# A change to a kernel

A Trainium2 kernel in Tile for eight cores. Each change is traced through the code before it is run; then its result is given, and at the end why.

## The inputs

From the reference program:

~~~python
kernel_name = 'mk_sandwich_d1_jaxref_r4_703b8e'
~~~

The reference program's inputs, by name, type and shape, before any split over the cores:

~~~text
L0_attn_u: bfloat16 [8, 2048, 256]
L0_attn_A_log: bfloat16 [64]
L0_attn_D: bfloat16 [256]
L0_attn_C_re: bfloat16 [256, 64]
L0_attn_C_im: bfloat16 [256, 64]
L0_attn_log_dt: bfloat16 [256]
L0_ffn_Wg: bfloat16 [8, 256]
L0_ffn_bg: bfloat16 [8]
L0_ffn_w1: bfloat16 [8, 512, 256]
L0_ffn_w2: bfloat16 [8, 256, 256]
~~~

## The kernel

This version passes the check below.

~~~python
import numpy as np
import concourse.bass as bass
import concourse.tile as tile
from concourse import mybir
F32 = mybir.dt.float32
F16 = mybir.dt.float16
BF16 = mybir.dt.bfloat16
ALU = mybir.AluOpType
ACTF = mybir.ActivationFunctionType
AX = mybir.AxisListType
PSUM = bass.MemoryType.PSUM
DRAM = bass.MemoryType.DRAM
GROUPS = [list(range(8))]
P = 128
NCH = 16
MC = 32
NS = 64
EPS = 1e-5
def input_shard_spec():
    ax = ("core_a", "core_b", "hbm")
    return {
        "L0_attn_u": (ax, None, None),
        "L0_attn_D": (ax,),
        "L0_attn_C_re": (ax, None),
        "L0_attn_log_dt": (ax,),
        "L0_ffn_w1": (ax, None, None),
        "L0_ffn_w2": (ax, None, None),
    }
def kernel(tc, ins, outs):
    nc = tc.nc
    out = outs[0]
    u = ins["L0_attn_u"]
    V, S, G, T = nc.vector, nc.scalar, nc.gpsimd, nc.tensor
    from contextlib import ExitStack
    with ExitStack() as es:
        cp = es.enter_context(tc.tile_pool(name="const", bufs=1))
        big = es.enter_context(tc.tile_pool(name="big", bufs=1))
        sm = es.enter_context(tc.tile_pool(name="small", bufs=3))
        wk = es.enter_context(tc.tile_pool(name="work", bufs=3))
        cvs = ExitStack()
        cv = cvs.enter_context(tc.tile_pool(name="conv", bufs=1))
        CW = 128 + 255 + 129 + 1 + 128 + 256
        cst = np.zeros((P, CW), np.float16)
        cst[:, 0:128] = np.eye(P)
        cst[np.arange(P), 128 + 127 - np.arange(P)] = 1.0
        cst[:, 383:512] = np.arange(129)[None, :]
        cst[:, 512] = -(127.0 - np.arange(P))
        cst[0, 513] = 1.0
        cst[0, 641 : 641 + 64] = 1.0
        cst[0, 641 + 128 + 64 : 641 + 256] = 1.0
        cst_t = nc.inline_tensor(cst, name="c_all")
        c16 = cp.tile([P, CW], F16, name="c16")
        xt = big.tile([P, NCH, 256], BF16, name="xt")
        prow = cp.tile([1, 128], BF16, name="prow")
        cd = cp.tile([MC, 2, NS], BF16, name="cd")
        S.dma_start(out=prow[:, 0:64], in_=ins["L0_attn_A_log"][:].rearrange("(o m) -> o m", o=1))
        S.dma_start(out=prow[:, 64:96], in_=ins["L0_attn_log_dt"][:].rearrange("(o m) -> o m", o=1))
        nc.sync.dma_start(out=xt[:, 0:4, :], in_=u[0, 0:512, :].rearrange("(c p) d -> p c d", p=P))
        G.dma_start(out=c16[:], in_=cst_t[:, :])
        S.dma_start(
            out=cd[:], in_=ins["L0_attn_C_re"][:, :].unsqueeze(1).to_broadcast([MC, 2, NS])
        )
        S.dma_start(out=prow[:, 96:128], in_=ins["L0_attn_D"][:].rearrange("(o m) -> o m", o=1))
        for g in range(1, 4):
            nc.sync.dma_start(
                out=xt[:, 4 * g : 4 * g + 4, :],
                in_=u[0, 512 * g : 512 * (g + 1), :].rearrange("(c p) d -> p c d", p=P),
            )
        w1n = cp.tile([P, 4, 256], BF16, name="w1n")
        nc.sync.dma_start(out=w1n[:], in_=ins["L0_ffn_w1"][0].rearrange("(b p) d -> p b d", p=P))
        w2n = cp.tile([P, 2, 256], BF16, name="w2n")
        nc.sync.dma_start(out=w2n[:], in_=ins["L0_ffn_w2"][0].rearrange("(b p) k -> p b k", p=P))
        wgn = cp.tile([8, 256], BF16, name="wgn")
        nc.sync.dma_start(out=wgn[:], in_=ins["L0_ffn_Wg"][:, :])
        bgb = cp.tile([P, 8], BF16, name="bgb")
        nc.sync.dma_start(out=bgb[:], in_=ins["L0_ffn_bg"][:].partition_broadcast(P))
        S.preload_act_table_set("natural_log_exp_and_others")
        idh = c16[:, 0:128]
        jbig = c16[:, 128:383]
        iota = c16[:, 383:512]
        row0 = c16[0:1, 513:641]
        half = [c16[0:1, 641:769], c16[0:1, 769:897]]
        eps_t = cp.tile([P, 1], F32, name="eps_t")
        V.memset(eps_t[:], EPS)
        ones = cp.tile([1, P], BF16, name="ones")
        V.memset(ones[:], 1.0)
        E1 = cv.tile([P, 16, 2, P], F16, name="E1")
        Gz = cv.tile([P, 16, 2, P], F16, name="Gz")
        AQ = cv.tile([P, 16, 8, 16], F32, name="AQ")
        aq = cv.tile([P, 16], F32, name="aq")
        um = cv.tile([P, 8, 17, MC], F16, name="um")
        T0 = cv.tile([P, MC, P], F16, name="T0")
        cnz = cv.tile([P, 16, 2], F16, name="cnz")
        V.memset(um[:, :, 0, :], 0.0)
        V.memset(E1[:, :, 0, 64:128], 0.0)
        V.memset(E1[:, :, 1, 0:64], 0.0)
        V.memset(Gz[64:128, :, 0, :], 0.0)
        V.memset(Gz[0:64, :, 1, :], 0.0)
        V.memset(AQ[:, :, :, 0:1], 0.0)
        V.memset(cnz[:], 0.0)
        def ln_consts(stats, n, want_nmr=True):
            sme = sm.tile([P, n], F32, name="sme")
            V.tensor_tensor(sme[:], stats[:, :, 1], stats[:, :, 4], op=ALU.add)
            dme = sm.tile([P, n], F32, name="dme")
            V.tensor_tensor(dme[:], stats[:, :, 1], stats[:, :, 4], op=ALU.subtract)
            vs = sm.tile([P, n], F32, name="vs")
            V.tensor_tensor(vs[:], stats[:, :, 2], stats[:, :, 5], op=ALU.add)
            d2 = sm.tile([P, n], F32, name="d2")
            V.scalar_tensor_tensor(d2[:], dme[:], 0.25, dme[:], op0=ALU.mult, op1=ALU.mult)
            var = sm.tile([P, n], F32, name="var")
            V.scalar_tensor_tensor(var[:], vs[:], 1.0 / 256, d2[:], op0=ALU.mult, op1=ALU.add)
            return sme, var
        def rstd_act(var, n):
            lv = sm.tile([P, n], F32, name="lv")
            S.activation(lv[:], var[:], ACTF.Ln, bias=eps_t[:])
            rs = sm.tile([P, n], F32, name="rs")
            S.activation(rs[:], lv[:], ACTF.Exp, scale=-0.5)
            return rs
        MAGIC = float(0x5F3759DF)
        def rstd_dve(var, n):
            v = sm.tile([P, n], F32, name="nv")
            V.tensor_scalar(v[:], var[:], EPS, None, op0=ALU.add)
            y = sm.tile([P, n], F32, name="ny")
            V.tensor_scalar(
                y[:].bitcast(mybir.dt.int32), v[:].bitcast(mybir.dt.int32), -0.5, MAGIC, op0=ALU.mult, op1=ALU.add
            )
            for _ in range(3):
                a = sm.tile([P, n], F32, name="na")
                V.scalar_tensor_tensor(a[:], y[:], -0.5, y[:], op0=ALU.mult, op1=ALU.mult)
                b = sm.tile([P, n], F32, name="nb")
                V.tensor_tensor(b[:], a[:], v[:], op=ALU.mult)
                y2 = sm.tile([P, n], F32, name="ny")
                V.scalar_tensor_tensor(y2[:], b[:], 1.5, y[:], op0=ALU.add, op1=ALU.mult)
                y = y2
            return y
        def neg_mean_rstd(sme, rs, n):
            nm = sm.tile([P, n], F32, name="nm")
            V.scalar_tensor_tensor(nm[:], sme[:], -0.5, rs[:], op0=ALU.mult, op1=ALU.mult)
            return nm
        ENG = mybir.EngineType
        ms = tc.manual_schedule(engines={ENG.PE, ENG.Activation, ENG.DVE})
        ms.__enter__()
        kp = cvs.enter_context(tc.tile_pool(name="kprep", bufs=1))
        kps_ = ExitStack()
        kpp = kps_.enter_context(tc.tile_pool(name="kps", bufs=1, space=PSUM))
        tpp = kps_.enter_context(tc.tile_pool(name="tpp", bufs=3, space=PSUM))
        pp = kpp.tile([P, 160], F32, name="pp")
        T.matmul(pp[:, 0:96], ones[:], prow[:, 0:96], start=True, stop=True)
        T.matmul(pp[0:64, 96:97], prow[:, 0:64], ones[:, 0:1], start=True, stop=True)
        T.matmul(pp[64:128, 96:97], prow[:, 0:64], ones[:, 0:1], start=True, stop=True)
        for h in range(2):
            T.matmul(
                pp[:, 97:113], half[h], prow[:, 64:96].rearrange("p (q h) -> p h q", h=2)[:, h, :],
                start=(h == 0), stop=(h == 1),
            )
        ep = kp.tile([P, 113], F32, name="ep")
        S.activation(ep[:], pp[:, 0:113], ACTF.Exp)
        lamb, dtb, lamc, dtp = ep[:, 0:64], ep[:, 64:96], ep[:, 96:97], ep[:, 97:113]
        neg = kp.tile([P, 1], F32, name="neg")
        G.tensor_copy(neg[:], c16[:, 512:513])
        idb = cp.tile([P, P], BF16, name="idb")
        G.tensor_copy(idb[:], idh)
        cwp = kpp.tile([P, MC + 16], BF16, name="cwp")
        ctp = cwp[:, 0:MC]
        T.transpose(ctp, cd[:].rearrange("m h n -> m (h n)"), idb[0:MC, 0:MC])
        nld = kp.tile([P, 16], F32, name="nld")
        Z = kp.tile([P, 16, 129], F32, name="Z")
        W = kp.tile([P, 16, 2, NS], F32, name="W")
        xs = cv.tile([P, 8, NCH, MC], F16, name="xs")
        wall = big.tile([P, 8, 1536], BF16, name="wall")
        wsrc = big.tile([P, 1536], BF16, name="wsrc")
        wps = kpp.tile([P, 12, P], BF16, name="wps")
        EX = kp.tile([P, 16, 129], F16, name="EX")
        kth = kp.tile([P, MC], F16, name="kth")
        wgT = cp.tile([P, 2, 8], F16, name="wgT")
        wgp = cwp[:, MC:].rearrange("p (h e) -> p h e", h=2)
        rs_, nm_, sv = {}, {}, {}
        def ln1_stats(g):
            st = sm.tile([P, 4, 6], F32, name="st1")
            for k in range(4):
                V.bn_stats(st[:, k, :], xt[:, 4 * g + k, :])
            sv[g] = ln_consts(st, 4)
        def ln1_rstd(g):
            rs_[g] = rstd_act(sv[g][1], 4)
        def ln1_nm(g):
            nm_[g] = neg_mean_rstd(sv[g][0], rs_[g], 4)
        def ln1_norm(g, k, eng):
            c = 4 * g + k
            dst = xs[:, :, c, :]
            src = xt[:, c, :].rearrange("p (s m) -> p s m", s=8)
            if eng == 0:
                V.tensor_scalar(dst, src, rs_[g][:, k : k + 1], nm_[g][:, k : k + 1], op0=ALU.mult, op1=ALU.add)
            else:
                S.activation(dst, src, ACTF.Identity, scale=rs_[g][:, k : k + 1], bias=nm_[g][:, k : k + 1])
        ln1_stats(0)
        ln1_rstd(0)
        V.tensor_scalar(nld[:], dtp, lamc, -1.0, op0=ALU.mult, op1=ALU.mult)
        G.tensor_tensor(
            Z[:],
            nld[:].unsqueeze(2).to_broadcast([P, 16, 129]),
            iota.unsqueeze(1).to_broadcast([P, 16, 129]),
            op=ALU.mult,
        )
        S.activation(aq[:], nld[:], ACTF.Exp, scale=128.0)
        ctv = ctp.rearrange("p (q h) -> p q h", h=2)
        V.tensor_copy(cnz[0:64, :, 0], ctv[0:64, :, 0])
        V.tensor_copy(cnz[64:128, :, 1], ctv[64:128, :, 1])
        ln1_stats(1)
        ln1_rstd(1)
        ln1_nm(0)
        ln1_norm(0, 0, 0)
        ln1_norm(0, 1, 0)
        ln1_norm(0, 2, 1)
        ln1_norm(0, 3, 1)
        G.tensor_tensor(
            W[:].rearrange("p q h n -> p (q h) n"),
            dtb.unsqueeze(2).to_broadcast([P, MC, NS]),
            lamb.unsqueeze(1).to_broadcast([P, MC, NS]),
            op=ALU.mult,
        )
        for h in range(2):
            for b in range(4):
                T.transpose(wps[:, 4 * h + b, :], w1n[:, b, 128 * h : 128 * h + 128], idb[:])
        for kb in range(2):
            for b in range(2):
                T.transpose(wps[:, 8 + 2 * kb + b, :], w2n[:, b, 128 * kb : 128 * kb + 128], idb[:])
        for h in range(2):
            T.transpose(wgp[:, h, :], wgn[:, 128 * h : 128 * h + 128], idb[0:8, 0:8])
        ln1_stats(2)
        ln1_rstd(2)
        ln1_nm(1)
        ln1_norm(1, 0, 0)
        ln1_norm(1, 1, 0)
        ln1_norm(1, 2, 1)
        ln1_norm(1, 3, 1)
        S.activation(EX[:, 0:8, :], Z[:, 0:8, :], ACTF.Exp)
        ln1_stats(3)
        ln1_rstd(3)
        ln1_nm(2)
        ln1_norm(2, 0, 0)
        ln1_norm(2, 1, 0)
        ln1_norm(2, 2, 0)
        ln1_norm(2, 3, 1)
        S.activation(EX[:, 8:16, :], Z[:, 8:16, :], ACTF.Exp)
        ln1_nm(3)
        ln1_norm(3, 0, 0)
        ln1_norm(3, 1, 0)
        ln1_norm(3, 2, 0)
        ln1_norm(3, 3, 1)
        kps = pp[:, 128:160]
        T.matmul(kps, row0, prow[:, 96:128], start=True, stop=False)
        for q in range(16):
            T.matmul(kps[:, 2 * q : 2 * q + 2], EX[:, q, 0:128], cnz[:, q, :], start=False, stop=(q == 15))
        V.tensor_copy(kth[:], kps)
        V.tensor_copy(wgT[:], wgp)
        S.activation(wsrc[:], wps[:].rearrange("p a b -> p (a b)"), ACTF.Copy)
        S.activation(E1[:, :, 0, 0:64], W[:, :, 0, :], ACTF.Exp, scale=neg[:])
        S.activation(E1[:, :, 1, 64:128], W[:, :, 1, :], ACTF.Exp, scale=neg[:])
        with tc.collective(replica_groups=GROUPS, shared_outs=[um[:], wall[:]], sems=2) as cx:
            i1 = cx.remote_dma_broadcast_einops(
                um[:, :, 1:17, :], xs[:], remote_sem=cx.sems[0], rearrange="R p S c m -> S p R c m"
            )
            i2 = cx.remote_dma_broadcast_einops(
                wall[:], wsrc[:], remote_sem=cx.sems[1], repeat="R p f -> S p R f"
            )
            cx.wait_inc(cx.sems[0], i1, acquire=[um[:]])
            cx.wait_inc(cx.sems[1], i2, acquire=[wall[:]])
        for q in range(16):
            G.tensor_copy(AQ[:, q, :, 1:16], aq[:, q : q + 1].unsqueeze(2).to_broadcast([P, 8, 15]))
        G.tensor_tensor(
            Gz[64:128, :, 1, :], EX[64:128, :, 1:129], cnz[64:128, :, 1:2].to_broadcast([64, 16, P]), op=ALU.mult
        )
        for ib in range(8):
            tps0 = tpp.tile([P, 16, MC], F32, name="tps0")
            for ii in range(16):
                i = 16 * ib + ii
                T.matmul(tps0[:, ii, :], jbig[:, 127 - i : 255 - i], kth[:], start=True, stop=True)
            dst = T0[:, :, 16 * ib : 16 * ib + 16].rearrange("p m i -> p i m")
            if ib % 2 == 0:
                V.tensor_copy(dst, tps0[:])
            else:
                S.activation(dst, tps0[:], ACTF.Copy)
            if ib == 4:
                V.tensor_tensor(
                    Gz[0:64, :, 0, :], EX[0:64, :, 1:129], cnz[0:64, :, 0:1].to_broadcast([64, 16, P]), op=ALU.mult
                )
        kps_.close()
        ys = cv.tile([P, 2, 8, 8, MC], F16, name="ys")
        yr = big.tile([P, 2, 8, 8, MC], F16, name="yr")
        with tc.tile_pool(name="vps", bufs=2, space=PSUM) as vpp, tc.tile_pool(name="yps", bufs=5, space=PSUM) as ypp:
            vt, yt, xt_ = {}, {}, {}
            def conv_v(g):
                vt[g] = vpp.tile([P, 4, P], F32, name="vp")
                for k in range(4):
                    q = 4 * g + k
                    for h in range(2):
                        T.matmul(
                            vt[g][:, k, :], E1[:, q, h, :], um[:, :, 0:16, 2 * q + h], start=(h == 0), stop=(h == 1)
                        )
            def conv_scan(g):
                sx = xt_[g] = wk.tile([P, 4, P], F16, name="sx")
                V.tensor_tensor_scan(
                    sx[:].rearrange("p k t -> p (k t)"),
                    AQ[:, 4 * g : 4 * g + 4].rearrange("p k b c -> p (k b c)"),
                    vt[g][:].rearrange("p k t -> p (k t)"),
                    0.0,
                    op0=ALU.mult,
                    op1=ALU.add,
                )
            def conv_y(g):
                for j in range(2):
                    yp = ypp.tile([P, 4, P], F32, name="yp")
                    for kk in range(4):
                        q, h = 4 * g + 2 * j + kk // 2, kk % 2
                        T.matmul(yp[:, kk, :], T0[:, 2 * q + h, :], um[:, :, 1:17, 2 * q + h], start=True, stop=False)
                        T.matmul(yp[:, kk, :], Gz[:, q, h, :], xt_[g][:, q - 4 * g, :], start=False, stop=True)
                    m0 = 8 * g + 4 * j
                    for cf in range(2):
                        dst = ys[:, cf, :, :, m0 : m0 + 4].rearrange("p b c m -> p m b c")
                        ysrc = yp[:].rearrange("p m (b f c) -> p m b f c", b=8, f=2)[:, :, :, cf, :]
                        if j == 0 or g < 2 or cf == 0:
                            S.activation(dst, ysrc, ACTF.Copy)
                        else:
                            V.tensor_copy(dst, ysrc)
            conv_v(0)
            conv_scan(0)
            conv_v(1)
            conv_scan(1)
            conv_y(0)
            conv_v(2)
            conv_scan(2)
            conv_y(1)
            conv_v(3)
            conv_scan(3)
            conv_y(2)
            conv_y(3)
            with tc.collective(replica_groups=GROUPS, shared_outs=[yr[:]], sems=2) as cx:
                inc = [
                    cx.remote_dma_broadcast_einops(
                        yr[:, pc], ys[:, pc], remote_sem=cx.sems[pc], rearrange="R p S c m -> S p R c m"
                    )
                    for pc in range(2)
                ]
                for pc in range(2):
                    cx.wait_inc(cx.sems[pc], inc[pc], acquire=[yr[:, pc]])
        cvs.close()
        late = es.enter_context(tc.tile_pool(name="late", bufs=1))
        t1 = late.tile([P, NCH, 256], F32, name="t1")
        xT = late.tile([P, 2, 2048], F16, name="xT")
        mine = late.tile([P, NCH, 256], BF16, name="mine")
        cres = cp.tile([P, NCH], F32, name="cres")
        ce = cp.tile([P, NCH, 8], F32, name="ce")
        mh = cp.tile([P, 16], F32, name="mh")
        G.memset(mh[:], -0.5)
        rk = cp.tile([P, 8], F32, name="rk")
        V.tensor_scalar(rk[:], iota[:, 0:8], -1.0, 8.0, op0=ALU.mult, op1=ALU.add)
        evp = es.enter_context(tc.tile_pool(name="evp", bufs=2))
        hps = es.enter_context(tc.tile_pool(name="hps", bufs=2, space=PSUM))
        ops_ = es.enter_context(tc.tile_pool(name="ops", bufs=2, space=PSUM))
        tps = es.enter_context(tc.tile_pool(name="tps", bufs=1, space=PSUM))
        def stats_(src, n, fast=False):
            st = sm.tile([P, n, 6], F32, name="st%d" % n)
            for k in range(n):
                V.bn_stats(st[:, k, :], src(k))
                yield
            dme = sm.tile([P, n], F32, name="dme%d" % n)
            V.tensor_tensor(dme[:], st[:, :, 1], st[:, :, 4], op=ALU.subtract)
            vs = sm.tile([P, n], F32, name="vs%d" % n)
            V.scalar_tensor_tensor(vs[:], st[:, :, 2], 256.0 * EPS, st[:, :, 5], op0=ALU.add, op1=ALU.add)
            sme = sm.tile([P, n], F32, name="sme%d" % n)
            V.tensor_tensor(sme[:], st[:, :, 1], st[:, :, 4], op=ALU.add)
            yield
            d2 = sm.tile([P, n], F32, name="d2%d" % n)
            V.scalar_tensor_tensor(d2[:], dme[:], 0.25, dme[:], op0=ALU.mult, op1=ALU.mult)
            yield
            var = sm.tile([P, n], F32, name="var%d" % n)
            V.scalar_tensor_tensor(var[:], vs[:], 1.0 / 256, d2[:], op0=ALU.mult, op1=ALU.add)
            rs = sm.tile([P, n], F32, name="rs%d" % n)
            G.tensor_tensor(rs[:], var[:], mh[:, 0:n], op=ALU.pow)
            for _ in range(0 if fast else 4):
                yield
            return sme, rs
        busy = []
        def stage(c0, n, fast):
            fh = c0 // 8
            sme, rs = yield from stats_(lambda k: yr[:, fh, :, (c0 + k) % 8, :], n, fast)
            for k in range(n):
                c = c0 + k
                V.scalar_tensor_tensor(
                    t1[:, c, :].rearrange("p (r m) -> p r m", r=8),
                    yr[:, fh, :, c % 8, :],
                    rs[:, k : k + 1],
                    xt[:, c, :].rearrange("p (r m) -> p r m", r=8),
                    op0=ALU.mult,
                    op1=ALU.add,
                )
                yield
            V.scalar_tensor_tensor(cres[:, c0 : c0 + n], sme[:], -0.5, rs[:], op0=ALU.mult, op1=ALU.mult)
            sme, rs = yield from stats_(lambda k: t1[:, c0 + k, :], n, fast)
            nm = neg_mean_rstd(sme, rs, n)
            yield
            xn = wk.tile([P, 4, 256], F16, name="xn")
            for k in range(n):
                if fast and k % 2:
                    V.tensor_scalar(
                        xn[:, k, :], t1[:, c0 + k, :], rs[:, k : k + 1], nm[:, k : k + 1], op0=ALU.mult, op1=ALU.add
                    )
                else:
                    S.activation(
                        xn[:, k, :], t1[:, c0 + k, :], ACTF.Identity, scale=rs[:, k : k + 1], bias=nm[:, k : k + 1]
                    )
                yield
            for _ in range(3):
                yield
            while busy:
                yield
            busy.append(c0)
            tp = tps.tile([P, 2, 512], F16, name="tp")
            for k in range(n):
                for h in range(2):
                    T.transpose(tp[:, h, 128 * k : 128 * k + 128], xn[:, k, 128 * h : 128 * h + 128], idh)
            for _ in range(3):
                yield
            for h in range(2):
                dst = xT[:, h, 128 * c0 : 128 * (c0 + n)]
                if fast and h:
                    V.tensor_copy(dst, tp[:, h, 0 : 128 * n])
                else:
                    S.activation(dst, tp[:, h, 0 : 128 * n], ACTF.Copy)
                yield
            for _ in range(2):
                yield
            lg = tps.tile([P, 4, 8], F32, name="lg")
            for k in range(n):
                for h in range(2):
                    T.matmul(
                        lg[:, k, :], xT[:, h, 128 * (c0 + k) : 128 * (c0 + k) + 128], wgT[:, h, :],
                        start=(h == 0), stop=(h == 1),
                    )
            for _ in range(3):
                yield
            sh = [P, n, 8]
            l1 = sm.tile(sh, F32, name="l1")
            V.tensor_tensor(l1[:], lg[:, 0:n, :], bgb[:].unsqueeze(1).to_broadcast(sh), op=ALU.add)
            busy.pop()
            yield
            sel, mx = [], []
            for r in range(2):
                m = sm.tile([P, n], F32, name="m%d" % r)
                V.tensor_reduce(m[:], l1[:], axis=AX.X, op=ALU.max)
                yield
                eq = sm.tile(sh, F32, name="eq%d" % r)
                V.tensor_tensor(eq[:], l1[:], m[:].unsqueeze(2).to_broadcast(sh), op=ALU.is_equal)
                yield
                V.tensor_tensor(eq[:], eq[:], rk[:].unsqueeze(1).to_broadcast(sh), op=ALU.mult)
                yield
                fm = sm.tile([P, n], F32, name="fm%d" % r)
                V.tensor_reduce(fm[:], eq[:], axis=AX.X, op=ALU.max)
                yield
                V.tensor_tensor(eq[:], eq[:], fm[:].unsqueeze(2).to_broadcast(sh), op=ALU.is_equal)
                yield
                sel.append(eq)
                mx.append(m)
                if r == 0:
                    l2 = sm.tile(sh, F32, name="l2")
                    V.scalar_tensor_tensor(l2[:], eq[:], -1e30, l1[:], op0=ALU.mult, op1=ALU.add)
                    l1 = l2
                    yield
            df = sm.tile([P, n], F32, name="df")
            V.tensor_tensor(df[:], mx[0][:], mx[1][:], op=ALU.subtract)
            yield
            th = sm.tile([P, n], F32, name="th")
            S.activation(th[:], df[:], ACTF.Tanh, scale=0.5)
            yield
            yield
            dif = sm.tile(sh, F32, name="dif")
            V.tensor_tensor(dif[:], sel[0][:], sel[1][:], op=ALU.subtract)
            sumv = sm.tile(sh, F32, name="sumv")
            V.tensor_tensor(sumv[:], sel[0][:], sel[1][:], op=ALU.add)
            yield
            V.tensor_tensor(dif[:], dif[:], th[:].unsqueeze(2).to_broadcast(sh), op=ALU.mult)
            yield
            V.tensor_tensor(dif[:], dif[:], sumv[:], op=ALU.add)
            yield
            V.tensor_scalar(ce[:, c0 : c0 + n, :], dif[:], 0.5, None, op0=ALU.mult)
            yield
        def finish(c0, n, acc):
            sme, rs = yield from stats_(lambda k: acc[:, k, :], n)
            nm = neg_mean_rstd(sme, rs, n)
            bb = sm.tile([P, n], F32, name="bb")
            V.tensor_tensor(bb[:], nm[:], cres[:, c0 : c0 + n], op=ALU.add)
            yield
            for k in range(n):
                ob = wk.tile([P, 256], F32, name="ob")
                S.activation(ob[:], acc[:, k, :], ACTF.Identity, scale=rs[:, k : k + 1], bias=bb[:, k : k + 1])
                G.tensor_tensor(mine[:, c0 + k, :], ob[:], t1[:, c0 + k, :], op=ALU.add)
                yield
            every = evp.tile([P, 8, 4, 256], BF16, name="every")
            with tc.collective(replica_groups=GROUPS, shared_outs=[every[:]], sems=1) as cx:
                i1 = cx.remote_dma_broadcast_einops(
                    every[:], mine[:, c0 : c0 + n, :], remote_sem=cx.sems[0], repeat="R p c d -> S p R c d"
                )
                cx.wait_inc(cx.sems[0], i1, acquire=[every[:]])
            for b in range(8):
                nc.sync.dma_start(
                    out=out[b, 128 * c0 : 128 * (c0 + n), :].rearrange("(c p) d -> p c d", p=P),
                    in_=every[:, b],
                )
            yield
        side = []
        def pull(n):
            for _ in range(n):
                for w in side[:2]:
                    if next(w, 0) == 0:
                        side.remove(w)
        def drain(w):
            while w in side:
                pull(1)
            for _ in w:
                pass
        accs, at = {}, {}
        def w1_step(g, e):
            w1e = wall[:, e, 0:1024].rearrange("p (h f) -> p h f", h=2)
            a = at[(g, e)] = wk.tile([P, 2, 512], F16, name="a")
            for b in range(2):
                gp = hps.tile([P, 512], F32, name="gp")
                up = hps.tile([P, 512], F32, name="up")
                for o, dst in ((0, gp), (256, up)):
                    for h in range(2):
                        T.matmul(
                            dst[:], w1e[:, h, o + 128 * b : o + 128 * b + 128], xT[:, h, 512 * g : 512 * g + 512],
                            start=(h == 0), stop=(h == 1),
                        )
                sg = wk.tile([P, 512], F16, name="sg")
                S.activation(sg[:], gp[:], ACTF.Silu)
                V.tensor_tensor(a[:, b, :], sg[:], up[:], op=ALU.mult)
                pull(1)
        def w2_step(g, e):
            w2e = wall[:, e, 1024:1536].rearrange("p (k d) -> p k d", k=2)
            a = at.pop((g, e))
            if e == 0:
                accs[g] = wk.tile([P, 4, 256], F32, name="acc")
            acc = accs[g]
            for k2 in range(2):
                op = ops_.tile([P, 2, 256], F32, name="op")
                for j in range(2):
                    k = 2 * k2 + j
                    for kb in range(2):
                        T.matmul(
                            op[:, j, :], a[:, kb, 128 * k : 128 * k + 128], w2e[:, kb, :],
                            start=(kb == 0), stop=(kb == 1),
                        )
                for j in range(2):
                    k = 2 * k2 + j
                    cs = ce[:, 4 * g + k, e : e + 1]
                    if j == 1:
                        if e == 0:
                            S.activation(acc[:, k, :], op[:, j, :], ACTF.Copy, scale=cs)
                        else:
                            oc = wk.tile([P, 256], F32, name="oc")
                            S.activation(oc[:], op[:, j, :], ACTF.Copy, scale=cs)
                            G.tensor_tensor(acc[:, k, :], acc[:, k, :], oc[:], op=ALU.add)
                    elif e == 0:
                        V.tensor_scalar(acc[:, k, :], op[:, j, :], cs, None, op0=ALU.mult)
                    else:
                        V.scalar_tensor_tensor(
                            acc[:, k, :], op[:, j, :], cs, acc[:, k, :], op0=ALU.mult, op1=ALU.add
                        )
                    pull(1)
        stages = [stage(4 * g, 4, g == 0) for g in range(4)]
        drain(stages[0])
        side.extend(stages[1:])
        steps = [(g, e) for g in range(4) for e in range(8)]
        prev = None
        for g, e in steps:
            if e == 0:
                drain(stages[g])
            w1_step(g, e)
            if prev is not None:
                w2_step(*prev)
                if prev[1] == 7:
                    side.insert(0, finish(4 * prev[0], 4, accs.pop(prev[0])))
            prev = (g, e)
        w2_step(*prev)
        side.append(finish(12, 4, accs.pop(3)))
        while side:
            drain(side[0])
        ms.__exit__(None, None, None)
~~~

## The check

Each version is built for the chip and then run in the instruction-level simulator with its race detector on. The run must end, and the outputs must be finite and agree with the reference within bounds. A version can fail by a data race, a semaphore race, a deadlock, NaN or inf, wrong values, a read of memory that it has not written, or a refusal by the build. The simulator fills memory that was never written with NaN and refuses most reads of bytes that still belong to an earlier tile. Tile gives a tile its slot at its first write; tiles of one tag take their slots in the order in which the code first writes them, while other ready work may be reordered; a deadlock over slots is found when the kernel is built. The race detector takes semaphore waits and drains, with what follows from them, as order. Queue order serves between TensorE's matmuls and transposes, except in the row-tile case below; on another engine it does not order a compute instruction's write after an earlier compute instruction's read, whatever the distance. It also counts as data races, when nothing orders them, two engines on one PSUM bank and 32-partition quadrant, reads included; two matmuls from different row tiles of one tiling mode into one bank and quadrant; and two Pool instructions in which different Q7 cores both read or both write the same 16 partitions, the cores being counted from each operand's start partition. A wait on an engine's compute instruction covers its earlier compute instructions. Most reads of SBUF or PSUM bytes last written under another tensor's name are refused, padding included.

## Change 1, to the kernel above

~~~diff
--- before.py
+++ after.py
@@ -349,14 +349,15 @@
         xT = late.tile([P, 2, 2048], F16, name="xT")
         mine = late.tile([P, NCH, 256], BF16, name="mine")
         cres = cp.tile([P, NCH], F32, name="cres")
-        ce = cp.tile([P, NCH, 8], F32, name="ce")
+        ce = cp.tile([P, NCH, 8], F16, name="ce")
         mh = cp.tile([P, 16], F32, name="mh")
         G.memset(mh[:], -0.5)
         rk = cp.tile([P, 8], F32, name="rk")
         V.tensor_scalar(rk[:], iota[:, 0:8], -1.0, 8.0, op0=ALU.mult, op1=ALU.add)
         evp = es.enter_context(tc.tile_pool(name="evp", bufs=2))
         hps = es.enter_context(tc.tile_pool(name="hps", bufs=2, space=PSUM))
-        ops_ = es.enter_context(tc.tile_pool(name="ops", bufs=2, space=PSUM))
+        ops_ = es.enter_context(tc.tile_pool(name="ops", bufs=1, space=PSUM))
+        cbp = es.enter_context(tc.tile_pool(name="cbp", bufs=1, space=PSUM))
         tps = es.enter_context(tc.tile_pool(name="tps", bufs=1, space=PSUM))
         def stats_(src, n, fast=False):
             st = sm.tile([P, n, 6], F32, name="st%d" % n)
@@ -430,7 +431,8 @@
                 yield
             for _ in range(2):
                 yield
-            lg = tps.tile([P, 4, 8], F32, name="lg")
+            cbt = cbp.tile([P, 512], F32, name="cb")
+            lg = cbt[:, 0:32].rearrange("p (c e) -> p c e", c=4)
             for k in range(n):
                 for h in range(2):
                     T.matmul(
@@ -519,68 +521,74 @@
             for _ in w:
                 pass
         accs, at = {}, {}
+        xw = {}
+        def scaled_x(g, e):
+            cb = cbp.tile([P, 512], F32, name="cb")
+            for k in range(4):
+                T.matmul(
+                    cb[:, 128 * k : 128 * k + 128], ce[:, 4 * g + k, e : e + 1].to_broadcast([P, P]), idh,
+                    start=True, stop=True,
+                )
+            cs = wk.tile([P, 512], F16, name="cs")
+            S.activation(cs[:], cb[:], ACTF.Copy)
+            xs_e = xw[(g, e)] = wk.tile([P, 2, 512], F16, name="xs_e")
+            G.tensor_tensor(
+                xs_e[:], xT[:, :, 512 * g : 512 * g + 512], cs[:].unsqueeze(1).to_broadcast([P, 2, 512]), op=ALU.mult
+            )
         def w1_step(g, e):
             w1e = wall[:, e, 0:1024].rearrange("p (h f) -> p h f", h=2)
             a = at[(g, e)] = wk.tile([P, 2, 512], F16, name="a")
+            xe = xw.pop((g, e))
             for b in range(2):
                 gp = hps.tile([P, 512], F32, name="gp")
                 up = hps.tile([P, 512], F32, name="up")
-                for o, dst in ((0, gp), (256, up)):
-                    for h in range(2):
-                        T.matmul(
-                            dst[:], w1e[:, h, o + 128 * b : o + 128 * b + 128], xT[:, h, 512 * g : 512 * g + 512],
-                            start=(h == 0), stop=(h == 1),
-                        )
+                for h in range(2):
+                    T.matmul(
+                        gp[:], w1e[:, h, 128 * b : 128 * b + 128], xT[:, h, 512 * g : 512 * g + 512],
+                        start=(h == 0), stop=(h == 1),
+                    )
+                for h in range(2):
+                    T.matmul(
+                        up[:], w1e[:, h, 256 + 128 * b : 256 + 128 * b + 128], xe[:, h, :],
+                        start=(h == 0), stop=(h == 1),
+                    )
                 sg = wk.tile([P, 512], F16, name="sg")
                 S.activation(sg[:], gp[:], ACTF.Silu)
                 V.tensor_tensor(a[:, b, :], sg[:], up[:], op=ALU.mult)
-                pull(1)
+                pull(3)
         def w2_step(g, e):
             w2e = wall[:, e, 1024:1536].rearrange("p (k d) -> p k d", k=2)
             a = at.pop((g, e))
             if e == 0:
-                accs[g] = wk.tile([P, 4, 256], F32, name="acc")
+                accs[g] = ops_.tile([P, 4, 256], F32, name="acc")
             acc = accs[g]
-            for k2 in range(2):
-                op = ops_.tile([P, 2, 256], F32, name="op")
-                for j in range(2):
-                    k = 2 * k2 + j
-                    for kb in range(2):
-                        T.matmul(
-                            op[:, j, :], a[:, kb, 128 * k : 128 * k + 128], w2e[:, kb, :],
-                            start=(kb == 0), stop=(kb == 1),
-                        )
-                for j in range(2):
-                    k = 2 * k2 + j
-                    cs = ce[:, 4 * g + k, e : e + 1]
-                    if j == 1:
-                        if e == 0:
-                            S.activation(acc[:, k, :], op[:, j, :], ACTF.Copy, scale=cs)
-                        else:
-                            oc = wk.tile([P, 256], F32, name="oc")
-                            S.activation(oc[:], op[:, j, :], ACTF.Copy, scale=cs)
-                            G.tensor_tensor(acc[:, k, :], acc[:, k, :], oc[:], op=ALU.add)
-                    elif e == 0:
-                        V.tensor_scalar(acc[:, k, :], op[:, j, :], cs, None, op0=ALU.mult)
-                    else:
-                        V.scalar_tensor_tensor(
-                            acc[:, k, :], op[:, j, :], cs, acc[:, k, :], op0=ALU.mult, op1=ALU.add
-                        )
-                    pull(1)
+            for k in range(4):
+                for kb in range(2):
+                    T.matmul(
+                        acc[:, k, :], a[:, kb, 128 * k : 128 * k + 128], w2e[:, kb, :],
+                        start=(e == 0 and kb == 0), stop=(e == 7 and kb == 1),
+                    )
+            if e == 7:
+                accs[g] = asb = wk.tile([P, 4, 256], F32, name="asb")
+                S.activation(asb[:, 0:2], acc[:, 0:2], ACTF.Copy)
+                V.tensor_copy(asb[:, 2:4], acc[:, 2:4])
         stages = [stage(4 * g, 4, g == 0) for g in range(4)]
         drain(stages[0])
         side.extend(stages[1:])
         steps = [(g, e) for g in range(4) for e in range(8)]
         prev = None
-        for g, e in steps:
-            if e == 0:
-                drain(stages[g])
+        scaled_x(0, 0)
+        for i, (g, e) in enumerate(steps):
             w1_step(g, e)
             if prev is not None:
                 w2_step(*prev)
                 if prev[1] == 7:
                     side.insert(0, finish(4 * prev[0], 4, accs.pop(prev[0])))
             prev = (g, e)
+            if i + 1 < len(steps):
+                if e == 7:
+                    drain(stages[g + 1])
+                scaled_x(*steps[i + 1])
         w2_step(*prev)
         side.append(finish(12, 4, accs.pop(3)))
         while side:
~~~

### Trace

1. Hunks, in the diff's order.
- `ce` changes from F32 to F16, still `[P, NCH, 8]` in `cp`.
- `ops_` drops to `bufs=1`. A new PSUM pool `cbp` has `bufs=1`.
- `lg` leaves `tps` and becomes a view of `cbt`, a `[P, 512]` F32 tile with name (and so tag) `cb`.
- New `scaled_x` allocates another `cb` tile, then `cs` and `xs_e` in `wk`.
- `w1_step` reads `xe` for the `up` half, and its pull goes from 1 to 3.
- `w2_step` accumulates all experts in a PSUM tile `acc` from `ops_`, copies to `asb` at e == 7, and has no pulls left.
- The main loop calls `scaled_x(0, 0)` first, then `scaled_x(*steps[i + 1])` at each trip's end, with the drain moved before it.

2. PSUM space. `hps` holds `gp` and `up` with two slots each, 4 banks. `acc` is 4·256·4 = 4096 bytes, 2 banks. `cb` is 2048 bytes, 1 bank. `tp` is 2·512·2 = 2048 bytes, 1 bank. The total is 8 of 8, so it fits exactly. In SBUF, `wk` swaps `acc` for the equal-sized `asb`, loses `oc` (1 KiB × 3), and gains `cs` (1 KiB × 3) and `xs_e` (2 KiB × 3), a net of 6 KiB per partition. The total of the remaining pools is not formed here.

3. Operands of `scaled_x`. The stationary operand is `ce[:, 4 * g + k, e : e + 1].to_broadcast([P, P])`, F16 with step 0, and the moving operand is `idh`, F16. The result is out[m, n] = sum over p of ce[p]·I[p, n] = ce[n], the token weight on every partition, as intended. Four starts in one bank are harmless here, since each group is a single matmul and nothing is added afterwards. `G.tensor_tensor` reads `xT` and `cs`, both SBUF, so Pool touches no PSUM. `ce` for group g is written by `stage`, which is drained before the group's first `scaled_x`. These operands close.

4. Slot of tag `cb`. Question: can `scaled_x` ask for the single slot while a stage's `lg` still holds it? `lg` is written by the router matmuls, and its last reader is `V.tensor_tensor(l1[:], lg[:, 0:n, :], ...)`, after `for _ in range(3): yield`. The `busy` list keeps two stages apart, but `scaled_x` never looks at `busy`. The yields therefore have to be counted.

5. Yields of a non-fast stage with n = 4, call j being the one that ends at yield j.
- First `stats_`: four `bn_stats` yields, one after `sme`, one after `d2`, four after `rs`: yields 1–10.
- The `t1` loop: 11–14.
- Second `stats_`: 15–24.
- After `nm`: 25.
- The `xn` loop: 26–29.
- Three idle yields: 30–32.
- `while busy` yields nothing for stage 1, since stage 0 has popped.
- Transposes, then three yields: 33–35.
- Copies to `xT`: 36–37.
- Two idle yields: 38–39.
- The `lg` matmuls run in call 40, with yields 40, 41 and 42 following.
- The `l1` read runs in call 43.

So `lg` is live after calls 40, 41 and 42.

6. Pull count by hand. After `drain(stages[0])`, `side` is [stage 1, stage 2, stage 3], and `pull` advances the first two. `next(w, 0)` gives None at a yield, so nothing is removed early. Each `w1_step` makes `pull(3)` twice, 6 calls for stage 1. Trip i = 0 ends at 6 calls, where `scaled_x(0, 1)` finds no `lg` from stage 1. Trip i = 3 ends at 24, also free. Trip i = 5 ends at 36, still before call 40. Trip i = 6 ends at 42. Stage 2 comes second in each pull, so it sits in `while busy` from call 33 on and takes nothing from stage 1.

7. Trip i = 6. It has e = 6, so `if e == 7: drain(stages[g + 1])` does not run, and `scaled_x(0, 7)` is called with stage 1 standing at yield 42. Its first `T.matmul` into `cb` needs the only slot, held by stage 1's `lg` until the `l1` add has read it. That add is written later: in trip i = 7, `w1_step(0, 7)` writes `V.tensor_tensor(a[:, b, :], sg[:], up[:], op=ALU.mult)` for b = 0 and only then `pull(3)`, whose first call is call 43.

8. Does that close a cycle? `tc.manual_schedule(engines={ENG.PE, ENG.Activation, ENG.DVE})` covers the Vector queue, so the `l1` add follows the b = 0 multiply there. The Trainium skill's TensorE page also gives Vector a strict FIFO queue.
- The multiply waits for `up`.
- `up` needs `xe[:, h, :]`, written by the Pool multiply from `cs`.
- `cs` is copied from `cb`.
- `cb` waits for the slot that the `l1` add releases.
- The `l1` add stands behind the multiply.

The cycle is closed, and the code fixes its arithmetic. Only a scheduler moving the Vector add forward could avoid it, and the manual schedule is printed against that.

9. Accumulation in `acc`. `acc[:, 0]` and `acc[:, 1]` fill one 2 KiB bank, and 2 and 3 the next. At e = 0, k = 0 starts and accumulates kb = 1; then k = 1 starts with `start=(e == 0 and kb == 0)`. The Trainium skill's PSUM page says such a first matmul clears the written bits over the whole bank on the quadrants it writes, leaving the data. At e = 1 the matmul for k = 0, kb = 0 has no start, finds clear bits and overwrites. Expert 0's contribution is lost for k = 0, and likewise for k = 2. On a chip, tokens routed to expert 0 in those chunks would come out finite but wrong. This second fault shows only if the program runs.

10. Remaining places. At e == 7, Scalar reads `acc[:, 0:2]` in one bank and Vector reads `acc[:, 2:4]` in the other, so no bank is shared. `asb` is what `finish` receives, and both halves are written. The next group's `acc` needs the slot after those copies, which precede it on their queues.

11. Weighing. The `cb` slot cycle of trip i = 6 is certain from the yield count and is met when the kernel is built. On a chip the cleared written bits would give wrong values, but only in a run. The forecast is a deadlock over the slot of `cb`, with the cleared written bits as the fallback.

Verdict before the run: it deadlocks (chance of passing: 2 in 100).

### Result

The version deadlocked.

~~~text
concourse.bass_interp.DeadlockException: Deadlock detected!
Tile cb_1130 (needed by I-1131, InstMatmult from kernel.py::528) is waiting for a slot of tag 'cb' (without tag= or offset=, a tile's tag is its name) of pool 'cbp' (bufs=1); all of that tag's slots are held by cb_1113.
If the tiles on a line above must be live at the same time, raise bufs= for their tag or give some of them another tag.
Core 0, ins I-1132, InstMatmult from kernel.py::528 deadlocked waiting for instruction I-1131, InstMatmult from kernel.py::528 to start in instruction I-1132
Core 0, ins I-1133, InstMatmult from kernel.py::528 deadlocked waiting for instruction I-1131, InstMatmult from kernel.py::528 to start in instruction I-1133
Core 0, ins I-1136, InstActivation from kernel.py::533 deadlocked waiting for instruction I-1131, InstMatmult from kernel.py::528 to complete in instruction I-1136
Core 0, ins I-1136, InstActivation from kernel.py::533 deadlocked waiting for instruction I-1133, InstMatmult from kernel.py::528 to complete in instruction I-1136
Core 0, ins I-1136, InstActivation from kernel.py::533 deadlocked waiting for instruction I-1134, InstMatmult 
~~~

## Why change 1 failed

Another version passed the same check. Against the failing version:

~~~diff
--- before.py
+++ after.py
@@ -381,7 +381,7 @@
             for _ in range(0 if fast else 4):
                 yield
             return sme, rs
-        busy = []
+        busy, lgb = [], []
         def stage(c0, n, fast):
             fh = c0 // 8
             sme, rs = yield from stats_(lambda k: yr[:, fh, :, (c0 + k) % 8, :], n, fast)
@@ -431,6 +431,7 @@
                 yield
             for _ in range(2):
                 yield
+            lgb.append(1)
             cbt = cbp.tile([P, 512], F32, name="cb")
             lg = cbt[:, 0:32].rearrange("p (c e) -> p c e", c=4)
             for k in range(n):
@@ -445,6 +446,7 @@
             l1 = sm.tile(sh, F32, name="l1")
             V.tensor_tensor(l1[:], lg[:, 0:n, :], bgb[:].unsqueeze(1).to_broadcast(sh), op=ALU.add)
             busy.pop()
+            lgb.pop()
             yield
             sel, mx = [], []
             for r in range(2):
@@ -512,7 +514,7 @@
         side = []
         def pull(n):
             for _ in range(n):
-                for w in side[:2]:
+                for w in side[:3]:
                     if next(w, 0) == 0:
                         side.remove(w)
         def drain(w):
@@ -523,6 +525,8 @@
         accs, at = {}, {}
         xw = {}
         def scaled_x(g, e):
+            while lgb:
+                pull(1)
             cb = cbp.tile([P, 512], F32, name="cb")
             for k in range(4):
                 T.matmul(
@@ -566,7 +570,7 @@
                 for kb in range(2):
                     T.matmul(
                         acc[:, k, :], a[:, kb, 128 * k : 128 * k + 128], w2e[:, kb, :],
-                        start=(e == 0 and kb == 0), stop=(e == 7 and kb == 1),
+                        start=(e == 0 and kb == 0 and k % 2 == 0), stop=(e == 7 and kb == 1 and k % 2 == 1),
                     )
             if e == 7:
                 accs[g] = asb = wk.tile([P, 4, 256], F32, name="asb")
~~~

`cbp` has one slot for the tag `cb`, and the change gives that tag two users: `cbt`, which holds the router logits `lg`, and the tile of `scaled_x`.

At the end of trip i = 6, stage 1 has had 7 × 6 = 42 calls. Call 40 wrote the eight `lg` matmuls, but the only reader, `V.tensor_tensor(l1[:], lg[:, 0:n, :], ...)`, comes in call 43. `scaled_x(0, 7)` therefore writes its first matmul while `lg` still holds the slot.

The ids agree: `cb_1113`, eight `lg` matmuls, eight matmuls of `w2_step(0, 5)`, then `cb_1130`. Matching them to these calls is an inference, since the message gives no line for the holder.

The `l1` add stands on the Vector queue behind the first `a` multiply of `w1_step(0, 7)`. That multiply needs `up`, which needs `xe`, then `cs`, then the waiting `cb`. The cycle is closed.

The deciding rule, that tiles of one tag get slots in written order and wait for a release, is stated with the check and shown in the message.

In the kernel before the change, `lg` had its own tag in `tps`, which only stages used, and `busy` kept them apart.

The repair cures the fault. `lgb.append(1)` and `lgb.pop()` bracket the life of `lg`, and `while lgb: pull(1)` writes the `l1` add before the next `cb`.

On a chip. The build stops while the instructions are being ordered, so no program exists and nothing reaches a chip.

The trace in hindsight. The forecast was right. Steps 5 to 8 decided it: the recount again gives `lg` written in call 40 and read in call 43, with 42 calls made by the end of trip 6, and the ids 1113 and 1130 fit.

Step 10 is false in "which precede it on their queues": the next `acc` is first written by a TensorE matmul, while the copies stand on the Scalar and Vector queues, so the slot's release orders them.

Step 9's lost expert 0 for k = 0 and k = 2 follows from the PSUM page and was not run in the failing version. The passing version does not have it, because `k % 2 == 0` leaves one start per bank. Step 2 left the SBUF total open; the build reported the slot cycle and no lack of space.

To carry over. When a change puts two users on a one-slot PSUM tag and one of them is a generator, count its yields at each point where the other user allocates, and check that the last read of the held tile is already written there.
